# A change to a kernel

A Trainium2 kernel in raw Bass for eight cores. Each change is traced through the code before it is run; then its result is given, and at the end why.

## The inputs

From the reference program:

~~~python
kernel_name = 'mk_sandwich_d1_jaxref_1024_47e4a7'
def setup_inputs(seed: int = 0):
    np.random.seed(seed)
    _w = jnp.asarray
    def _L0_attn_setup():
        import jax, jax.numpy as jnp
        import numpy as np
        DIM = 1024
        HEADS = 16
        DIM_HEAD = 64
        B, S = (4, 2048)
        key = jax.random.key(seed)
        ks = jax.random.split(key, 6)
        sd = 1.0 / np.sqrt(DIM)
        return {'latents': jax.random.normal(ks[0], (B, S, DIM), dtype=jnp.float32), 'ln_gamma': jnp.ones((DIM,), dtype=jnp.float32), 'ln_beta': jnp.zeros((DIM,), dtype=jnp.float32), 'Wq': jax.random.normal(ks[1], (DIM, HEADS * DIM_HEAD), dtype=jnp.float32) * sd, 'Wk': jax.random.normal(ks[2], (DIM, HEADS * DIM_HEAD), dtype=jnp.float32) * sd, 'Wv': jax.random.normal(ks[3], (DIM, HEADS * DIM_HEAD), dtype=jnp.float32) * sd, 'Wo': jax.random.normal(ks[4], (HEADS * DIM_HEAD, DIM), dtype=jnp.float32) * sd}
    _L0_attn_in = _L0_attn_setup()
    def _L0_ffn_setup():
        import jax, jax.numpy as jnp
        import numpy as np
        DIM = 1024
        def _reference_tuple_inner(x, W_r, W_k, W_v, mu_r, mu_k):
            B, T, C = x.shape
            x_prev = jnp.concatenate([jnp.zeros((B, 1, C), x.dtype), x[:, :-1, :]], axis=1)
            xr = mu_r * x + (1.0 - mu_r) * x_prev
            xk = mu_k * x + (1.0 - mu_k) * x_prev
            r = jax.nn.sigmoid(jnp.einsum('btc,dc->btd', xr, W_r))
            k = jnp.einsum('btc,dc->btd', xk, W_k)
            k_act = jnp.square(jax.nn.relu(k))
            out = r * jnp.einsum('btc,dc->btd', k_act, W_v)
            new_state = x[:, -1, :]
            return (out, new_state)
        key = jax.random.key(seed)
        ks = jax.random.split(key, 6)
        B, T, C = (8, 2048, DIM)
        x = jax.random.normal(ks[0], (B, T, C), dtype=jnp.float32)
        s = 1.0 / np.sqrt(C)
        W_r = jax.random.uniform(ks[1], (C, C), jnp.float32, -s, s)
        W_k = jax.random.uniform(ks[2], (C, C), jnp.float32, -s, s)
        W_v = jax.random.uniform(ks[3], (C, C), jnp.float32, -s, s)
        mu_r = jax.random.uniform(ks[4], (C,), jnp.float32)
        mu_k = jax.random.uniform(ks[5], (C,), jnp.float32)
        return {'x': x, 'W_r': W_r, 'W_k': W_k, 'W_v': W_v, 'mu_r': mu_r, 'mu_k': mu_k}
    _L0_ffn_in = _L0_ffn_setup()
    _d = {
        "L0_attn_latents": _L0_attn_in["latents"],
        "L0_attn_ln_gamma": _L0_attn_in["ln_gamma"],
        "L0_attn_ln_beta": _L0_attn_in["ln_beta"],
        "L0_attn_Wq": _L0_attn_in["Wq"],
        "L0_attn_Wk": _L0_attn_in["Wk"],
        "L0_attn_Wv": _L0_attn_in["Wv"],
        "L0_attn_Wo": _L0_attn_in["Wo"],
        "L0_ffn_W_r": _L0_ffn_in["W_r"],
        "L0_ffn_W_k": _L0_ffn_in["W_k"],
        "L0_ffn_W_v": _L0_ffn_in["W_v"],
        "L0_ffn_mu_r": _L0_ffn_in["mu_r"],
        "L0_ffn_mu_k": _L0_ffn_in["mu_k"],
    }
    _x0 = _d["L0_attn_latents"]
    _d["L0_attn_latents"] = jax.random.normal(jax.random.fold_in(jax.random.key(seed), 1), (8, 4096, 1024), dtype=_x0.dtype)
    del _x0
    return _d
~~~

## The kernel

This version passes the check below. Parts that the changes do not touch are left out, as marked.

~~~python
import numpy as np
import concourse.bass as bass
import concourse.mybir as mybir
from concourse.bass_utils import run_bass_kernel_spmd
F32 = mybir.dt.float32
BF16 = mybir.dt.bfloat16
U8 = mybir.dt.uint8
AF = mybir.ActivationFunctionType
ALU = mybir.AluOpType
AX = mybir.AxisListType
EPS = 1e-5
S, D = 4096, 1024
CT = D // 128
NT = S // 128
NCH = S // 512
NP = 8
P1 = 3
P2 = NP - P1
NITEM = NP * 16
NB = NITEM * 8
NU = NITEM * 16
# ... lines 22 to 28 stand in the diff
        return i // 16, i % 16
    j = i - P1 * 16
    return P1 + (j % (2 * P2)) // 2, 2 * (j // (2 * P2)) + j % 2
TAIL_BANKS = 4
LAG_O = 13
def make_groups():
    seq = []
    m = 16
    for p in range(1, P1):
        pend = None
        for ch in range(NCH):
            for is_q in (0, 1):
                seq.append(("kq", p, ch, is_q, m))
                if pend is not None:
                    seq.append(("nrm", pend))
                    pend = None
                if m % 4 == 3:
                    pend = m // 4
                m += 1
# ... lines 48 to 67 stand in the diff
        if c == 0:
            seq += [("gap", 0, n) for n in range(14)]
# ... lines 70 to 80 left out
    groups, slots = [], {}
    for grp in seq:
# ... lines 83 to 91 stand in the diff
        elif kind == "gap":
            parts = (0, 0)
        else:
            parts = ((4, 4), (3, 3, 2))[flip]
# ... lines 96 to 110 left out
GROUPS, SLOTS = make_groups()
REAL = [x for x in GROUPS if x[0] is not None]
KIND_OF = [x[3:] for x in REAL]
G_OF = {x[3:]: x[0] for x in REAL}
TAIL = min(x[0] for x in REAL if x[1] is None)
ENDS = {}
for _x in GROUPS:
    if _x[1] is not None:
        ENDS.setdefault(_x[2], []).append(_x)
ENDS_AT = {x[3:]: x[2] for x in GROUPS if x[1] is not None}
LATE = [x for x in GROUPS if x[1] is None]
def bank_of(g):
    return 7 if g < TAIL else (g - TAIL) % TAIL_BANKS
# ... lines 124 to 149 stand in the diff
    out = []
    if kind == "o":
        t, ec = grp[5:]
# ... lines 153 to 172 left out
        t, ec = grp[5:]
# ... lines 174 to 185 left out
        t, ec = grp[5:]
# ... lines 187 to 193 left out
W_SEQ = []
# ... lines 195 to 206 left out
W_OF, _wn = {}, [0, 0]
for _name, _wc, _buf, _b in W_SEQ:
# ... lines 209 to 215 stand in the diff
    w1_h = nc.dram_tensor("w1", [128, CT * 640], F32, kind="ExternalInput").ap()
    w2a_h = nc.dram_tensor("w2a", [128, CT * 512], F32, kind="ExternalInput").ap()
    w2b_h = nc.dram_tensor("w2b", [128, CT * 1920], F32, kind="ExternalInput").ap()
    wf_h = {n: nc.dram_tensor(n, [128, CT * D], F32, kind="ExternalInput").ap()
# ... lines 220 to 223 left out
    muk_h = nc.dram_tensor("muk", [128, CT], F32, kind="ExternalInput").ap()
    out_h = nc.dram_tensor("out", [S, D], F32, kind="ExternalOutput").ap()
# ... lines 226 to 232 stand in the diff
    def sem(name):
        return nc.alloc_semaphore(name)
    def sems(name, n):
        return [sem(f"{name}{i}") for i in range(n)]
    d_x = sems("d_x", 4)
# ... lines 238 to 240 left out
    d_wb = sem("d_wb")
    d_xt = sem("d_xt")
    d_xs = sems("d_xs", 2)
    d_qs = sems("d_qs", 3)
    d_q = sems("d_q", 3)
# ... lines 246 to 256 stand in the diff
    s_stat = sem("s_stat")
# ... lines 258 to 260 left out
    s_tev = sem("s_tev")
# ... lines 262 to 265 left out
    s_sq = sem("s_sq")
    s_pn = sem("s_pn")
    s_pnr = sem("s_pnr")
    s_rf = sem("s_rf")
    s_prod = sem("s_prod")
    s_root = sem("s_root")
    s_bias = sem("s_bias")
    s_sct = sem("s_sct")
    s_exp = sem("s_exp")
    s_vs = sem("s_vs")
    s_oev = sem("s_oev")
    s_att = sem("s_att")
    s_fmm = sem("s_fmm")
    s_fev = sem("s_fev")
    s_fea = sem("s_fea")
# ... lines 281 to 299 stand in the diff
        return nc.alloc_sbuf_tensor_at(name, [128, cols], dtype, offset=base + offset)
    k1_sb = at("k1_sb", P1 * S, BF16, 0)
# ... lines 302 to 308 left out
    xall_sb = at("xall_sb", NCH * CT * 512, BF16, 49152)
    x_sb = at("x_sb", 4 * D, F32, 114688)
    xa_sb = at("xa_sb", EB * D, BF16, 180224)
    xs_sb = [at("xs0_sb", CT * 512, BF16, 169984), at("xs1_sb", CT * 512, BF16, 161792)]
# ... lines 313 to 315 left out
    rt_sb = at("rt_sb", 4 * D, BF16, 24576)
# ... lines 317 to 323 stand in the diff
    rec_sb = at("rec_sb", 256, F32, o6 + 2048)
    attb_sb = at("attb_sb", 512, BF16, o6 + 3072)
# ... lines 326 to 334 stand in the diff
    qm_sb = at("qm_sb", 32, F32, o6 + 19264)
    rf_sb = at("rf_sb", 80, F32, o6 + 16384)
    gcol = at("gcol", CT, F32, o6 + 16704)
    bcol = at("bcol", CT, F32, o6 + 16736)
    const = at("const", 16, F32, o6 + 19392)
    msk_c, half_c, nhalf_c, ceps2_c = (const[:, 0:4], const[:, 4:9], const[:, 9:10], const[:, 10:11])
# ... lines 341 to 347 stand in the diff
    mv_sb = at("mv_sb", 12, F32, o6 + 19840)
    ve_sb = at("ve_sb", 6, F32, o6 + 19904)
    rs_sb = at("rs_sb", 6, F32, o6 + 19936)
    ps = nc.alloc_psum_tensor("ps", [128, 4096], F32)
# ... lines 352 to 356 left out
    def n_dma(i, k):
        return 16 * (i // k + 1)
    def bank(g, n=512):
        return ps[:, 512 * bank_of(g):512 * bank_of(g) + n]
    def x_chunk(ch, c, n0=0, n=512):
        o = (ch * CT + c) * 512 + n0
        return xall_sb[:, o:o + n]
    def k_at(p, c0, n):
        if p < P1:
            return k1_sb[:, p * S + c0:p * S + c0 + n]
        return k2_sb[:, (p - P1) * S + c0:(p - P1) * S + c0 + n]
# ... lines 368 to 373 left out
    def q_index(p, ch):
        return p * NCH + ch if p < P1 else P1 * NCH + P2 * ch + p - P1
# ... lines 376 to 396 stand in the diff
        if n >= 3:
            e.wait_ge(d_qs[n % 3], n_dma(n - 3, 3))
            e.wait_ge(s_sq, m_of_q(n - 3) + 1)
    def run_sync(e):
        for i in range(NT):
            if i >= 4:
# ... lines 403 to 412 stand in the diff
            if n >= 3:
# ... lines 414 to 417 left out
        def attn_store(i):
            p, q = item_of(i)
# ... lines 420 to 435 stand in the diff
                e.wait_ge(d_at[s], 16 * n // 2)
            if c == 0:
                e.wait_ge(s_vs, ATT_END)
            else:
                e.wait_ge(s_fmm, G_OF[("o", c - 1, 3, 1)] + 1)
            e.dma_start(out=at3_sb[:].rearrange("p (c t) -> p c t", t=512),
                        in_=attn_hbm[:, c * 512:(c + 1) * 512].rearrange("(c p) t -> p c t", p=128)
                        ).then_inc(d_at3, 16)
# ... lines 444 to 450 stand in the diff
            e.dma_start(out=wf_sb[buf][:], in_=wf_hbm[name]).then_inc(d_wl[buf], 16)
        def transposes(c):
# ... lines 453 to 459 stand in the diff
                e.dma_start_transpose(out=xnT_sb[:, k * 528 + 16:k * 528 + 528],
# ... lines 461 to 478 stand in the diff
            if b % 16 == 2 and b >= 18 and b // 16 + 2 < NITEM // 2:
# ... lines 480 to 489 left out
        rest = [n for n in range(len(W_SEQ)) if n in w_at.get(NB + 1, ())]
        attn_store(NITEM - 1)
        at3_load(NCH - 1)
        for n in rest:
# ... lines 494 to 501 stand in the diff
        def rstd(i):
# ... lines 503 to 506 left out
            e.activation(sc, mv_sb[:, 2 * (i % 4) + 1:2 * (i % 4) + 2], AF.Ln, scale=1.0 + EPS,
                         bias=ceps2_c)
            e.drain()
            e.activation(sc, sc, AF.Exp, scale=-0.5).then_inc(s_rstd, 1)
# ... lines 511 to 531 left out
        for ch in range(NCH + 2):
            for t in range(4):
# ... lines 534 to 538 left out
                if ch >= 2:
                    if t < 2:
                        key_or_query(ch - 2, t)
# ... lines 542 to 570 stand in the diff
                n = T_OF[("o", c, t)]
                if ec == 0:
                    wait_t_free(e, n)
# ... lines 574 to 584 stand in the diff
                e.wait_ge(s_fmm, g + 1)
                e.activation(k1r_sb[:, (i % 2) * 512:(i % 2 + 1) * 512], bank(g),
                             AF.Relu).then_inc(s_fea, 1)
    def run_vector(e):
# ... lines 589 to 601 left out
        for i in range(NT + 1):
# ... lines 603 to 610 left out
            if i >= 1:
# ... lines 612 to 615 left out
                e.tensor_scalar(xa_sb[:, (k % EB) * D:(k % EB + 1) * D],
                                x_sb[:, (k % 4) * D:(k % 4 + 1) * D],
                                mv_sb[:, 2 * (k % 4):2 * (k % 4) + 1], rs_sb[:, k % 4:k % 4 + 1],
                                ALU.subtract, ALU.mult).then_inc(s_xa, 1)
# ... lines 620 to 642 stand in the diff
        e.wait_ge(s_pn, 5)
# ... lines 644 to 648 left out
        def emptied(grp):
# ... lines 650 to 652 left out
            if kind == "kq":
# ... lines 654 to 663 left out
                e.tensor_copy(dst, bank(g)).then_inc(s_fev, 1)
            elif kind in ("va", "vb"):
                ch, it = rest
                o = (4 * ch + it) * P2 * 128 + (512 if kind == "vb" else 0)
                n = P2 * 128 - 512 if kind == "vb" else 512
                e.wait_ge(s_fmm, g + 1)
                e.tensor_copy(v2_sb[:, o:o + n], bank(g, n)).then_inc(s_fev, 1)
            elif kind == "nrm":
# ... lines 672 to 685 stand in the diff
                i = 8 * c + f
                if i >= 2:
                    e.wait_ge(s_ksq, i - 1)
                e.wait_ge(s_fmm, g + 1)
                e.tensor_scalar_max(k1r_sb[:, (i % 2) * 512:(i % 2 + 1) * 512], bank(g),
                                    0.0).then_inc(s_fev, 1)
            else:
                c, t, ec = rest
                n = T_OF[(kind, c, t)]
# ... lines 695 to 704 stand in the diff
                                           1.0, bank(g), ALU.add, ALU.mult).then_inc(s_fev, 1)
                else:
                    e.tensor_copy(t_half(n, ec), bank(g)).then_inc(s_fev, 1)
        def half_stats(n, ec, i, k, eps, signal):
            e.drain()
            d = ln[i % 2]
            e.bn_stats(d["st"][:, 6 * ec:6 * ec + 6], t_half(n, ec))
            if ec == 1:
                e.drain()
                e.bn_aggr(d["mv"][k], d["st"])
                e.drain()
                e.tensor_scalar_add(d["ve"][k], d["mv"][k][:, 1:2], eps).then_inc(signal, 1)
        def normed(dst, src, i, k):
            d = ln[i % 2]
            return e.tensor_scalar(dst, src, d["mv"][k][:, 0:1], d["rs"][k], ALU.subtract, ALU.mult)
# ... lines 720 to 733 stand in the diff
                half_stats(T_OF[("o", c, k)], ec, i, 0, EPS, s_a3)
# ... lines 735 to 754 stand in the diff
                normed(xn_sb[i % 2][:], x1[:], i, 1).then_inc(s_xn, 1)
            elif stage == "X":
                e.wait_ge(d_tr[k], 16 * (c + 1))
                if c >= 1:
                    e.wait_ge(s_fmm, G_OF[("r", c - 1, 3, 1)] + 1)
                mixed(xr_sb, mur_c, c, k, s_xr)
            elif stage == "Y":
                if c >= 1:
                    e.wait_ge(s_fmm, G_OF[("k", c - 1, 7)] + 1)
                mixed(xk_sb, muk_c, c, k, s_xk)
            elif stage == "Z":
                e.drain()
                e.tensor_copy(xnT3[:, :, 15:16], xnT3[:, :, 527:528]).then_inc(s_mix, 1)
            elif stage == "vs":
                half_stats(T_OF[("v", c, k)], rest[0], i, 2, 4.0 * EPS, s_a5)
# ... lines 770 to 776 stand in the diff
                if i >= 1:
                    e.wait_ge(s_att, i)
                e.tensor_copy(os_sb[:], ps[:, 6 * 512:7 * 512]).then_inc(s_oev, 1)
            elif step == 1:
                e.drain()
                e.tensor_copy(rec_sb[0:64, :], os_sb[64:128, 256:512])
                e.tensor_copy(rec_sb[64:128, :], os_sb[0:64, 256:512])
                e.drain()
                e.tensor_tensor(rec_sb[:], rec_sb[:], os_sb[:, 256:512], ALU.add)
            elif step in (2, 3):
                e.drain()
                h = rec_sb[:, 128 * (step - 2):128 * (step - 1)]
                e.reciprocal(h, h)
            else:
                e.drain()
                if i >= 2:
# ... lines 793 to 815 stand in the diff
        e.wait_ge(s_id, 1)
        def turn(ch, c):
            n = ch * CT + c
            e.wait_ge(s_xa, 4 * (ch + 1))
            if n >= 3:
                e.wait_ge(s_tev, n - 2)
# ... lines 822 to 846 left out
        def norms(dst):
            for j in range(4):
                mm = e.matmul(dst[32 * j:32 * j + 32, :], onesw[:], sq_sb[:, j * 512:(j + 1) * 512],
# ... lines 850 to 856 stand in the diff
            e.wait_ge(s_sq, 4 * n + 4)
            if n:
                e.wait_ge(s_pnr, n)
            norms(ps[:, 3 * 512:4 * 512]).then_inc(s_pn, 1)
        for ch in range(1, NCH + 2):
# ... lines 862 to 875 left out
        def wait_ready(g):
            kind, *rest = KIND_OF[g]
            if g >= TAIL:
                if g - TAIL < TAIL_BANKS:
                    e.wait_ge(s_exp, NU)
                else:
                    wait_emptied(e, g - TAIL_BANKS)
            elif g >= 1:
# ... lines 884 to 892 stand in the diff
                e.wait_ge(s_rf, rest[0] + 1)
            elif kind != "vb":
# ... lines 895 to 903 left out
                else:
                    e.wait_ge(s_ksq, CT * (c + 1))
        def operands(g, c, j):
            kind, *rest = KIND_OF[g]
            if kind == "kq":
                p, ch, is_q, _ = rest
# ... lines 910 to 921 stand in the diff
            if kind == "k":
                o = c * D + rest[1] * 128 + 32 * j
                return w[:, o:o + 32], xk_sb[:, c * 512:(c + 1) * 512], 512
            _, t, ec = rest
# ... lines 926 to 1001 left out
    def run_gpsimd(e):
# ... lines 1003 to 1009 left out
        e.wait_ge(s_one, 1)
# ... lines 1011 to 1026 stand in the diff
        e.wait_ge(s_const, 1)
        for m in range(2 * NCH):
# ... lines 1029 to 1036 left out
                e.dma_start(out=w2a_sb[:], in_=w2a_h).then_inc(d_w2, 16)
        root(0)
# ... lines 1039 to 1066 stand in the diff
            if stage == "os" and rest[0] == 1:
# ... lines 1068 to 1133 stand in the diff
        block.vector(run_vector)
        block.tensor(run_tensor)
        block.gpsimd(run_gpsimd)
    return nc
def _prep_inputs(L0_attn_latents, L0_attn_ln_gamma, L0_attn_ln_beta, L0_attn_Wq,
# ... lines 1139 to 1142 left out
    cols = lambda a, lo, hi: rows(np.asarray(a)[:, lo * 128:hi * 128]).reshape(128, -1)
    pair = lambda a: a.reshape(D, NP, 2, 2, 32).transpose(0, 1, 3, 2, 4).reshape(D, D)
# ... lines 1145 to 1155 stand in the diff
        "wv": f(rows(np.asarray(L0_ffn_W_v).T).reshape(128, -1)),
# ... lines 1157 to 1164 left out
    B = x.shape[0]
# ... lines 1166 to 1169 left out
~~~

## The check

Each version is built for the chip and then run in the instruction-level simulator with its race detector on. The run must end, and the outputs must be finite and agree with the reference within bounds. A version can fail by a data race, a semaphore race, a deadlock, NaN or inf, wrong values, a read of memory that it has not written, or a refusal by the build. The simulator fills memory that was never written with NaN and refuses most reads of bytes that still belong to an earlier tile.

## Change 1, to the kernel above

~~~diff
--- before.py
+++ after.py
@@ -22,7 +22,7 @@
 SC = 3
 EB = 6
 VLAG = 2
-FB = 16
+FB = 6
 ATT_END = 8 * P1 * 16
 def item_of(i):
     if i < P1 * 16:
@@ -48,20 +48,24 @@
         seq.append(("nrm", pend))
         seq.append(("fin", p))
     pend = None
-    for ch in range(NCH):
-        for r in range(2 * P2):
-            seq.append(("kq", P1 + r % P2, ch, int(r >= P2), m))
-            if pend is not None:
+    for is_q in (0, 1):
+        for ch in range(NCH):
+            for r in range(P2):
+                seq.append(("kq", P1 + r, ch, is_q, m))
+                if pend is not None:
+                    seq.append(("nrm", pend))
+                    pend = None
+                if m % 4 == 3:
+                    pend = m // 4
+                m += 1
+            if not is_q:
+                for it in range(4):
+                    seq.append(("va", ch, it))
+                    seq.append(("vb", ch, it))
+            elif ch % 4 == 3:
                 seq.append(("nrm", pend))
+                seq.append(("fin", P1 + ch // 4))
                 pend = None
-            if m % 4 == 3:
-                pend = m // 4
-            m += 1
-        for it in range(4):
-            seq.append(("va", ch, it))
-            seq.append(("vb", ch, it))
-    seq.append(("nrm", pend))
-    seq.append(("fin", P1))
     tiles = [(t, ec) for t in range(4) for ec in range(2)]
     for c in range(NCH):
         seq += [("o", c, t, ec) for t, ec in tiles]
@@ -83,9 +87,7 @@
         kind = grp[0]
         if kind == "o" and grp[2:] == (0, 0):
             b = max(b, ATT_END + 16 * P2 * (grp[1] + 1) + LAG_O)
-        if kind in ("kq", "va"):
-            parts = (4, 4)
-        elif kind == "vb":
+        if kind == "vb":
             parts = (8,)
         elif kind in ("nrm", "fin"):
             parts = (1,)
@@ -124,26 +126,19 @@
 EV_OF = []
 _n = {"d": 0, "a": 0}
 for _x in REAL:
-    _who = "a" if _x[1] is None and _x[3] in ("o", "r", "k") else "d"
+    _who = "a" if _x[3] == "r" or (_x[1] is None and _x[3] in ("o", "k")) else "d"
     _n[_who] += 1
     EV_OF.append((_who, _n[_who]))
-T_OF, X3_OF, T_KIND, X3_KIND, TH_OF = {}, {}, [], [], {}
+T_OF, T_KIND, T_COUNT = {}, [], []
 for _x in REAL:
-    if _x[3] in ("o", "v", "r") and _x[6] == 0:
-        _tile = _x[3:6]
-        if _x[3] == "r":
-            if _x[1] is None:
-                continue
-            TH_OF[_tile[1:]] = len(TH_OF) + 1
-        T_OF[_tile] = len(T_KIND)
-        T_KIND.append(_tile)
-        if _x[3] != "r":
-            X3_OF[_tile] = len(X3_KIND)
-            X3_KIND.append(_tile)
+    if _x[3] in ("o", "v") and _x[6] == 0:
+        T_OF[_x[3:6]] = len(T_KIND)
+        T_KIND.append(_x[3:6])
+        T_COUNT.append(sum(k[0] == _x[3] for k in T_KIND[(len(T_KIND) - 1) % 4::4]))
 TH_AT = {}
 for _x in REAL:
-    if _x[3] == "r" and _x[6] == 1 and _x[1] is not None:
-        TH_AT.setdefault(2 * _x[2] + 5, []).append(_x[4:6])
+    if _x[3] == "r" and _x[1] is not None:
+        TH_AT.setdefault(2 * _x[2] + 2, []).append(_x)
 def followups(grp):
     kind = grp[3]
     c = grp[4]
@@ -209,7 +204,56 @@
     _wn[_buf] += 1
     W_OF[(_name, _wc)] = (_buf, _wn[_buf])
 def norm_range(p):
-    return (4 * p, 4 * p + 4, 1) if p < P1 else (4 * P1, 4 * NP, P2)
+    if p < P1:
+        return 4 * p, 4 * p + 4
+    return (4 * P1, 4 * P1 + 15) if p == P1 else (4 * P1 + 15, 4 * NP)
+def bias_range(p):
+    if p < P1:
+        return p, 1
+    return P1 + P2 * (p - P1), P2
+def bias_of(i):
+    pair, q = item_of(i)
+    return pair if pair < P1 or q < 8 else pair + P2
+FIN_ALL = ("fin", P1 + 1)
+PRECAST = {34: "wo", 40: "wr", 46: "wk", 52: "wv"}
+XS_END = [G_OF[("vb", ch, 3)] for ch in range(NCH)]
+XS_END += [next(x[0] for x in REAL if x[3] == "kq" and x[4:7] == (NP - 1, ch, 1)) for ch in range(NCH)]
+COST = {"sq": 0.45, "ksq": 0.45, "os": 1.1, "vs": 1.1, "B": 0.9, "C": 0.8, "C2": 1.4, "D": 0.9,
+        "X": 1.05, "Y": 1.05, "Z": 0.3, "E": 0.9}
+def pieces(grp):
+    kind = grp[3]
+    if kind == "kq":
+        return [("sq", grp[7], grp[0])]
+    out = []
+    if kind == "k":
+        out.append(("ksq", grp[4], grp[5]))
+    for what in followups(grp):
+        out.append(what)
+        if what[0] == "C":
+            out.append(("C2",) + what[1:])
+    return out
+def plan_pieces():
+    plan, queue = [], []
+    for b in range(NB + 8):
+        step = (b - 9) % 8 if b >= 9 else 7
+        room = 1.95 - (0.75, 1.1, 1.05, 1.05, 0.55, 0, 0, 0)[step]
+        now = []
+        for grp in ENDS.get(b, ()):
+            if grp[0] is not None and EV_OF[grp[0]][0] == "d":
+                room -= 0.75
+            for what in pieces(grp):
+                if what[0] in ("sq", "ksq"):
+                    now.append(what)
+                    room -= COST[what[0]]
+                else:
+                    queue.append(what)
+        while queue and room >= 0.6 * COST[queue[0][0]]:
+            room -= COST[queue[0][0]]
+            now.append(queue.pop(0))
+        plan.append(now)
+    plan[-1] += queue
+    return plan
+PLAN = plan_pieces()
 def build_nc():
     nc = bass.Bass("TRN2", target_bir_lowering=False)
     x_h = nc.dram_tensor("x", [S, D], F32, kind="ExternalInput").ap()
@@ -226,7 +270,6 @@
     xt_hbm = nc.dram_tensor("xt_h", [NCH * 128, CT * 512], BF16, kind="Internal").ap()
     qt_hbm = nc.dram_tensor("qt_h", [NP * 128, S], BF16, kind="Internal").ap()
     attn_hbm = nc.dram_tensor("attn_h", [D, S], BF16, kind="Internal").ap()
-    x1_hbm = nc.dram_tensor("x1_h", [S, D], F32, kind="Internal").ap()
     xn_hbm = nc.dram_tensor("xn_h", [S, D], BF16, kind="Internal").ap()
     wf_hbm = {n: nc.dram_tensor(n + "_b", [128, CT * D], BF16, kind="Internal").ap()
               for n in ("wo", "wr", "wk", "wv")}
@@ -246,11 +289,11 @@
     d_at = sems("d_at", 2)
     d_at3 = sem("d_at3")
     d_wl = sems("d_wl", 2)
-    d_x3 = sems("d_x3", 2)
-    d_x1w = sems("d_x1w", 2)
+    d_acc = sems("d_acc", 4)
+    d_x1w = sems("d_x1w", 4)
     d_xn = sems("d_xn", 2)
     d_tr = sems("d_tr", CT)
-    d_out = sems("d_out", 2)
+    d_out = sems("d_out", 4)
     s_const = sem("s_const")
     s_one = sem("s_one")
     s_id = sem("s_id")
@@ -281,19 +324,16 @@
     s_a3 = sem("s_a3")
     s_r3 = sem("s_r3")
     s_n3 = sem("s_n3")
-    s_x1 = sem("s_x1")
     s_a4 = sem("s_a4")
     s_r4 = sem("s_r4")
     s_xn = sem("s_xn")
     s_xr = sem("s_xr")
     s_xk = sem("s_xk")
     s_mix = sem("s_mix")
-    s_th = sem("s_th")
     s_ksq = sem("s_ksq")
     s_a5 = sem("s_a5")
     s_r5 = sem("s_r5")
     s_n5 = sem("s_n5")
-    s_res = sem("s_res")
     fence = nc.alloc_sbuf_tensor("fence", [128, 212800], U8)
     base = 16512
     def at(name, cols, dtype, offset):
@@ -317,7 +357,7 @@
     kact_sb = at("kact_sb", CT * 512, BF16, 32768)
     wf_sb = [at("wf0_sb", CT * D, BF16, 131072), at("wf1_sb", CT * D, BF16, 147456)]
     xnT_sb = at("xnT_sb", CT * 528, BF16, 163840)
-    T_sb = [at("T0_sb", D, F32, 172288), at("T1_sb", D, F32, 40960)]
+    T_sb = [at(f"T{i}_sb", D, F32, o) for i, o in enumerate((172288, 40960, 45056, 192512 + 7168))]
     k1r_sb = at("k1r_sb", 2 * 512, BF16, 176384)
     o6 = 192512
     os_sb = at("os_sb", 512, F32, o6)
@@ -326,9 +366,8 @@
     q_sb = at("q_sb", 3 * 512, BF16, o6 + 4096)
     qst_sb = at("qst_sb", 3 * 512, BF16, o6 + 7168)
     sq_sb = at("sq_sb", 4 * 512, BF16, o6 + 10240)
-    x3_sb = [at("x30_sb", D, F32, 45056), at("x31_sb", D, F32, o6 + 7168)]
     xn_sb = [at("xn0_sb", D, BF16, o6 + 11264), at("xn1_sb", D, BF16, o6 + 14336)]
-    tmp_sb = at("tmp_sb", 512, F32, o6 + 16384)
+    tmp_sb = at("tmp_sb", 1024, BF16, o6 + 16384)
     ident_sb = at("ident_sb", 128, BF16, o6 + 18432)
     onesw = at("onesw", 32, BF16, o6 + 18688)
     ones_f = at("ones_f", 128, F32, o6 + 18752)
@@ -341,7 +380,7 @@
     km_sb = at("km_sb", 10, F32, o6 + 19456)
     prod_sb = at("prod_sb", 5, F32, o6 + 19520)
     root_sb = at("root_sb", 5, F32, o6 + 19552)
-    bias_cols = at("bias_cols", NP, F32, o6 + 19584)
+    bias_cols = at("bias_cols", P1 + 2 * P2, F32, o6 + 19968)
     mur_c = [at("mur_c", CT, F32, o6 + 19616), at("mur1_c", CT, F32, o6 + 19648)]
     muk_c = [at("muk_c", CT, F32, o6 + 19680), at("muk1_c", CT, F32, o6 + 19712)]
     st_sb = at("st_sb", 24, F32, o6 + 19744)
@@ -376,21 +415,20 @@
     def m_of_q(n):
         if n < P1 * NCH:
             return 2 * n + 1
-        return 2 * P1 * NCH + 2 * P2 * ((n - P1 * NCH) // P2) + P2 + (n - P1 * NCH) % P2
+        return 2 * P1 * NCH + P2 * NCH + n - P1 * NCH
     def wait_emptied(e, g):
         who, n = EV_OF[g]
         e.wait_ge(s_fea if who == "a" else s_fev, n)
     def wait_t_free(e, n):
-        if n >= 2:
-            kind, c, t = T_KIND[n - 2]
+        if n >= 4:
+            kind, c, t = T_KIND[n - 4]
             if kind == "o":
-                e.wait_ge(s_x1, 4 * c + t + 1)
-            elif kind == "v":
-                e.wait_ge(s_res, 4 * c + t + 1)
+                e.wait_ge(s_xn, 4 * c + t + 1)
+                e.wait_ge(d_x1w[n % 4], 16 * T_COUNT[n - 4])
             else:
-                e.wait_ge(s_th, TH_OF[(c, t)])
+                e.wait_ge(d_out[n % 4], 16 * T_COUNT[n - 4])
     def t_half(n, ec):
-        return T_sb[n % 2][:, 512 * ec:512 * ec + 512]
+        return T_sb[n % 4][:, 512 * ec:512 * ec + 512]
     def qst_at(n):
         return qst_sb[:, (n % 3) * 512:(n % 3 + 1) * 512]
     def wait_qst_free(e, n):
@@ -403,10 +441,6 @@
                 e.wait_ge(s_xa, i - 3)
             e.dma_start(out=x_sb[:, (i % 4) * D:(i % 4 + 1) * D],
                         in_=x_h[i * 128:(i + 1) * 128, :]).then_inc(d_x[i % 4], 16)
-        for ch in range(NCH):
-            e.wait_ge(s_tev, CT * (ch + 1))
-            e.dma_start(out=xt_hbm[ch * 128:(ch + 1) * 128, :],
-                        in_=xall_sb[:, ch * CT * 512:(ch + 1) * CT * 512]).then_inc(d_xt, 16)
         def q_load(n):
             p, q0 = item_of(2 * n)
             e.wait_ge(d_qs[n % 3], n_dma(n, 3))
@@ -420,16 +454,17 @@
             e.wait_ge(s_att, i + 1)
             e.dma_start(out=attn_hbm[p * 128:(p + 1) * 128, q * 256:(q + 1) * 256],
                         in_=attb_sb[:, (i % 2) * 256:(i % 2 + 1) * 256]).then_inc(d_at[i % 2], 16)
-        def xs_load(ch):
-            if ch == 0:
+        def xs_load(n):
+            if n == 0:
                 e.wait_ge(s_pv, NT)
-            elif ch == 1:
+            elif n == 1:
                 e.wait_ge(s_fmm, G_OF[("fin", P1 - 1)] + 1)
             else:
-                e.wait_ge(s_fmm, G_OF[("vb", ch - 2, 3)] + 1)
+                e.wait_ge(s_fmm, XS_END[n - 2] + 1)
             e.wait_ge(d_xt, 16 * NCH)
-            e.dma_start(out=xs_sb[ch % 2][:], in_=xt_hbm[ch * 128:(ch + 1) * 128, :]
-                        ).then_inc(d_xs[ch % 2], 16)
+            ch = n % NCH
+            e.dma_start(out=xs_sb[n % 2][:], in_=xt_hbm[ch * 128:(ch + 1) * 128, :]
+                        ).then_inc(d_xs[n % 2], 16)
         def at3_load(c):
             n = P1 * 16 + 2 * P2 * (c + 1)
             for s in range(2):
@@ -444,7 +479,7 @@
         def weight_load(n):
             name, wc, buf, before = W_SEQ[n]
             if before is None:
-                wait_emptied(e, G_OF[("fin", P1)])
+                e.wait_ge(s_fmm, (XS_END[NCH - 1] if n == 0 else G_OF[FIN_ALL]) + 1)
                 e.wait_ge(d_wb, 64)
             else:
                 e.wait_ge(s_fmm, before + 1)
@@ -453,7 +488,7 @@
             for s in range(2):
                 e.wait_ge(d_xn[s], 32 * (c + 1))
             if c == 0:
-                wait_emptied(e, G_OF[("fin", P1)])
+                wait_emptied(e, G_OF[FIN_ALL])
             else:
                 e.wait_ge(s_mix, c)
             for k in range(CT):
@@ -461,18 +496,22 @@
                                       in_=xn_hbm[c * 512:(c + 1) * 512, k * 128:(k + 1) * 128]
                                       ).then_inc(d_tr[k], 16)
         xs_at = {FB: 0, ENDS_AT[("fin", P1 - 1)] + 1: 1}
-        for ch in range(2, NCH):
-            xs_at[ENDS_AT[("vb", ch - 2, 3)] + 1] = ch
+        for n in range(2, 2 * NCH):
+            xs_at[ENDS_AT[KIND_OF[XS_END[n - 2]]] + 1] = n
         at3_at = {ATT_END + 16 * P2 * (c + 1) + 7: c for c in range(NCH - 1)}
         w_at = {}
         for n, (_, _, _, before) in enumerate(W_SEQ):
-            b = ENDS_AT[("fin", P1)] + 2 + n if before is None else ENDS_AT.get(KIND_OF[before], NB) + 1
+            b = ENDS_AT[FIN_ALL] + 2 + n if before is None else ENDS_AT.get(KIND_OF[before], NB) + 1
             w_at.setdefault(b, []).append(n)
         tr_at = {ENDS_AT[("gap", 0, 2)] + 2: 0}
         for c in range(1, NCH - 1):
             tr_at[ENDS_AT[("k", c - 1, 6)] + 2] = c
         for n in range(3):
             q_load(n)
+        for ch in range(NCH):
+            e.wait_ge(s_tev, CT * (ch + 1))
+            e.dma_start(out=xt_hbm[ch * 128:(ch + 1) * 128, :],
+                        in_=xall_sb[:, ch * CT * 512:(ch + 1) * CT * 512]).then_inc(d_xt, 16)
         for b in range(NB + 1):
             if b % 8 == 6 and b >= 14:
                 attn_store((b - 14) // 8)
@@ -494,8 +533,8 @@
             if W_SEQ[n][0:2] == ("wr", NCH - 1):
                 transposes(NCH - 1)
             weight_load(n)
-        for s in range(2):
-            e.wait_ge(d_out[s], 16 * NT // 2)
+        for s in range(4):
+            e.wait_ge(d_out[s], 16 * max(T_COUNT[n] for n in range(s, len(T_KIND), 4) if T_KIND[n][0] == "v"))
     def run_scalar(e):
         e.wait_ge(s_const, 1)
         e.wait_ge(d_wc, 64)
@@ -542,29 +581,29 @@
                     else:
                         value(ch - 2, 2 * t - 4)
                         value(ch - 2, 2 * t - 3)
-        def tanh_tile(c, t):
-            n = T_OF[("r", c, t)]
-            wait_emptied(e, G_OF[("r", c, t, 1)])
+        def gate(g, c, t, ec):
             if c >= 1:
-                e.wait_ge(s_fmm, G_OF[("v", c - 1, t, 1)] + 1)
-                wait_emptied(e, G_OF[("v", c - 1, t, 1)])
-            e.activation(rt_sb[:, t * D:(t + 1) * D], T_sb[n % 2][:], AF.Tanh,
-                         scale=0.5).then_inc(s_th, 1)
+                wait_emptied(e, G_OF[("v", c - 1, t, ec)])
+            e.wait_ge(s_fmm, g + 1)
+            e.activation(rt_sb[:, t * D + ec * 512:t * D + ec * 512 + 512], bank(g), AF.Tanh,
+                         scale=0.5).then_inc(s_fea, 1)
         for u in range(NU):
-            for c, t in TH_AT.get(u, ()):
-                tanh_tile(c, t)
+            for g, _, _, _, c, t, ec in TH_AT.get(u, ()):
+                gate(g, c, t, ec)
             if u % 256 == 0 and u // 256 <= P1:
                 e.wait_ge(s_bias, u // 256 + 1)
+            elif u == 16 * (P1 * 16 + 4 * 2 * P2):
+                e.wait_ge(s_bias, P1 + 2)
             if u % 2 == 0 and u >= EB:
                 e.wait_ge(s_vs, (u - EB) // 2 + 1)
             e.wait_ge(s_sct, u + 1)
-            pair = item_of(u // 16)[0]
+            k = bias_of(u // 16)
             e.activation(exp_sb[:, (u % EB) * 1024:(u % EB + 1) * 1024],
                          ps[:, (u % SC) * 1024:(u % SC + 1) * 1024], AF.Exp,
-                         bias=bias_cols[:, pair:pair + 1], scale=0.125).then_inc(s_exp, 1)
+                         bias=bias_cols[:, k:k + 1], scale=0.125).then_inc(s_exp, 1)
         for u in range(NU, NU + 16):
-            for c, t in TH_AT.get(u, ()):
-                tanh_tile(c, t)
+            for g, _, _, _, c, t, ec in TH_AT.get(u, ()):
+                gate(g, c, t, ec)
         for g, _, _, kind, c, *rest in LATE:
             if kind == "o":
                 t, ec = rest
@@ -574,11 +613,7 @@
                 e.wait_ge(s_fmm, g + 1)
                 e.activation(t_half(n, ec), bank(g), AF.Copy).then_inc(s_fea, 1)
             elif kind == "r":
-                t, ec = rest
-                wait_emptied(e, G_OF[("v", c - 1, t, ec)])
-                e.wait_ge(s_fmm, g + 1)
-                e.activation(rt_sb[:, t * D + ec * 512:t * D + ec * 512 + 512], bank(g), AF.Tanh,
-                             scale=0.5).then_inc(s_fea, 1)
+                gate(g, c, *rest)
             elif kind == "k":
                 i = 8 * c + rest[0]
                 e.wait_ge(s_ksq, i - 1)
@@ -620,23 +655,26 @@
             if i in (17, 25):
                 norm_column((i - 17) // 8, (i - 17) // 8 + 1).then_inc(s_pnr, 1)
         def fin_parts(p):
-            n0, n1, _ = norm_range(p)
+            n0, n1 = norm_range(p)
             e.drain()
             for j in range(4):
                 op = e.tensor_scalar_mul(rf_sb[:, j:4 * (n1 - n0):4], qm_sb[:, n0:n1], msk_c[:, j:j + 1])
             op.then_inc(s_rf, 1)
         def fin_max(p, src):
-            n0, n1, np_ = norm_range(p)
-            return e.reduce_max(km_sb[:, 0:2 * np_],
-                                src[:, 0:4 * (n1 - n0)].rearrange("p (c r) -> p r c", r=2 * np_),
-                                axis=AX.X)
+            if p < P1:
+                return e.reduce_max(km_sb[:, 0:2], src[:, 0:16].rearrange("p (c r) -> p r c", r=2), axis=AX.X)
+            nk = P2 * NCH if p == P1 else 0
+            if nk:
+                e.reduce_max(km_sb[:, 0:P2], src[:, 0:nk].rearrange("p (c r) -> p r c", r=P2), axis=AX.X)
+            return e.reduce_max(km_sb[:, P2:2 * P2],
+                                src[:, nk:nk + 4 * P2].rearrange("p (c r) -> p r c", r=P2), axis=AX.X)
         def fin_bias(p):
-            np_ = norm_range(p)[2]
+            k, n = bias_range(p)
             e.drain()
-            e.scalar_tensor_tensor(prod_sb[:, 0:np_], km_sb[:, 0:np_], 1.0 / 64.0,
-                                   km_sb[:, np_:2 * np_], ALU.mult, ALU.mult).then_inc(s_prod, 1)
+            e.scalar_tensor_tensor(prod_sb[:, 0:n], km_sb[:, 0:n], 1.0 / 64.0,
+                                   km_sb[:, n:2 * n], ALU.mult, ALU.mult).then_inc(s_prod, 1)
             e.wait_ge(s_root, p + 1)
-            e.tensor_scalar_mul(bias_cols[:, p:p + np_], root_sb[:, 0:np_], -1.0).then_inc(s_bias, 1)
+            e.tensor_scalar_mul(bias_cols[:, k:k + n], root_sb[:, 0:n], -1.0).then_inc(s_bias, 1)
         norm_column(2, 3).then_inc(s_pnr, 1)
         norm_column(3, 4).then_inc(s_pnr, 1)
         fin_parts(0)
@@ -672,14 +710,14 @@
                 n = rest[0]
                 e.wait_ge(s_fmm, g + 1)
                 e.reduce_max(qm_sb[:, n:n + 1], bank(g), axis=AX.X).then_inc(s_fev, 1)
-                for p in range(1, P1 + 1):
+                for p in range(1, P1 + 2):
                     if norm_range(p)[1] == n + 1:
                         fin_parts(p)
             elif kind == "fin":
                 e.wait_ge(s_fmm, g + 1)
                 fin_max(rest[0], bank(g)).then_inc(s_fev, 1)
                 fin_bias(rest[0])
-                if rest[0] == P1:
+                if rest[0] == P1 + 1:
                     e.memset(xnT3[:, :, 15:16], 0.0)
             elif kind == "k":
                 c, f = rest
@@ -695,10 +733,7 @@
                 if ec == 0:
                     wait_t_free(e, n)
                 if kind == "v":
-                    if (c, t) in TH_OF:
-                        e.wait_ge(s_th, TH_OF[(c, t)])
-                    else:
-                        wait_emptied(e, G_OF[("r", c, t, 1)])
+                    wait_emptied(e, G_OF[("r", c, t, ec)])
                 e.wait_ge(s_fmm, g + 1)
                 if kind == "v":
                     e.scalar_tensor_tensor(t_half(n, ec), rt_sb[:, t * D + ec * 512:t * D + ec * 512 + 512],
@@ -720,14 +755,34 @@
         def mixed(dst, mu, c, k, signal):
             x = xnT3[:, k, 16:528]
             xp = xnT3[:, k, 15:527]
+            tmp = tmp_sb[:, (k % 2) * 512:(k % 2 + 1) * 512]
             e.drain()
-            e.tensor_scalar_mul(tmp_sb[:], xp, mu[1][:, k:k + 1])
+            e.tensor_scalar_mul(tmp, xp, mu[1][:, k:k + 1])
             e.drain()
-            e.scalar_tensor_tensor(dst[:, k * 512:(k + 1) * 512], x, mu[0][:, k:k + 1], tmp_sb[:],
+            e.scalar_tensor_tensor(dst[:, k * 512:(k + 1) * 512], x, mu[0][:, k:k + 1], tmp,
                                    ALU.mult, ALU.add).then_inc(signal, 1)
-        def behind(stage, c, k, *rest):
+        def behind(stage, c, k=0, *rest):
             i = 4 * c + k
-            if stage == "os":
+            if stage == "sq":
+                m, g = c, k
+                p, ch, is_q = KIND_OF[g][1:4]
+                src = qst_at(q_index(p, ch)) if is_q else k_at(p, ch * 512, 512)
+                if m >= 2 * NCH + 4:
+                    e.wait_ge(s_fmm, G_OF[("nrm", m // 4 - 1)] + 1)
+                else:
+                    e.wait_ge(s_pn, m // 4)
+                wait_emptied(e, g)
+                e.tensor_tensor(sq_sb[:, (m % 4) * 512:(m % 4 + 1) * 512], src, src,
+                                ALU.mult).then_inc(s_sq, 1)
+            elif stage == "ksq":
+                f = k
+                i = 8 * c + f
+                k1 = k1r_sb[:, (i % 2) * 512:(i % 2 + 1) * 512]
+                if c >= 1:
+                    e.wait_ge(s_fmm, G_OF[("v", c - 1, 3, 1)] + 1)
+                wait_emptied(e, G_OF[("k", c, f)])
+                e.tensor_tensor(kact_sb[:, f * 512:(f + 1) * 512], k1, k1, ALU.mult).then_inc(s_ksq, 1)
+            elif stage == "os":
                 ec = rest[0]
                 g = G_OF[("o", c, k, ec)]
                 wait_emptied(e, g)
@@ -735,20 +790,22 @@
             elif stage == "B":
                 n = T_OF[("o", c, k)]
                 e.wait_ge(s_r3, i + 1)
-                normed(T_sb[n % 2][:], T_sb[n % 2][:], i, 0).then_inc(s_n3, 1)
-            elif stage == "C":
-                x1 = x3_sb[X3_OF[("o", c, k)] % 2]
+                normed(T_sb[n % 4][:], T_sb[n % 4][:], i, 0).then_inc(s_n3, 1)
+            elif stage in ("C", "C2"):
+                n = T_OF[("o", c, k)]
+                x1 = T_sb[n % 4]
                 d = ln[i % 2]
+                half = 0 if stage == "C" else 1
                 e.drain()
-                e.wait_ge(s_x1, i + 1)
-                for half in range(2):
-                    e.bn_stats(d["st"][:, 6 * half:6 * half + 6], x1[:, 512 * half:512 * half + 512])
-                e.drain()
-                e.bn_aggr(d["mv"][1], d["st"])
-                e.drain()
-                e.tensor_scalar_add(d["ve"][1], d["mv"][1][:, 1:2], EPS).then_inc(s_a4, 1)
+                e.wait_ge(d_acc[n % 4], 16 * T_COUNT[n])
+                e.bn_stats(d["st"][:, 6 * half:6 * half + 6], x1[:, 512 * half:512 * half + 512])
+                if half:
+                    e.drain()
+                    e.bn_aggr(d["mv"][1], d["st"])
+                    e.drain()
+                    e.tensor_scalar_add(d["ve"][1], d["mv"][1][:, 1:2], EPS).then_inc(s_a4, 1)
             elif stage == "D":
-                x1 = x3_sb[X3_OF[("o", c, k)] % 2]
+                x1 = T_sb[T_OF[("o", c, k)] % 4]
                 if i >= 2:
                     e.wait_ge(d_xn[i % 2], n_dma(i - 2, 2))
                 e.wait_ge(s_r4, i + 1)
@@ -770,7 +827,7 @@
             else:
                 n = T_OF[("v", c, k)]
                 e.wait_ge(s_r5, i + 1)
-                normed(T_sb[n % 2][:], T_sb[n % 2][:], i, 2).then_inc(s_n5, 1)
+                normed(T_sb[n % 4][:], T_sb[n % 4][:], i, 2).then_inc(s_n5, 1)
         def attention(i, step):
             if step == 0:
                 e.wait_ge(s_vs, 8 * (i + 1))
@@ -793,23 +850,19 @@
                     e.wait_ge(d_at[i % 2], n_dma(i - 2, 2))
                 e.tensor_tensor(attb_sb[:, (i % 2) * 256:(i % 2 + 1) * 256], os_sb[:, 0:256], rec_sb[:],
                                 ALU.mult).then_inc(s_att, 1)
-        for b in range(NB + 6):
+        for b in range(NB + 8):
             step = (b - 9) % 8
-            if b >= 9 and step == 0:
+            if 9 <= b < 9 + 8 * NITEM and step == 0:
                 attention((b - 9) // 8, 0)
             for grp in ENDS.get(b, ()):
                 emptied(grp)
-            if b >= 9 and 1 <= step <= 4:
+            if 9 < b < 9 + 8 * NITEM and 1 <= step <= 4:
                 attention((b - 9) // 8, step)
-            for grp in ENDS.get(b, ()):
-                for what in followups(grp)[:1]:
-                    behind(*what)
-            for grp in ENDS.get(b - 1, ()):
-                for what in followups(grp)[1:]:
-                    behind(*what)
+            for what in PLAN[b]:
+                behind(*what)
         for grp in LATE:
             emptied(grp)
-            for what in followups(grp):
+            for what in pieces(grp):
                 behind(*what)
     def run_tensor(e):
         e.wait_ge(s_const, 1)
@@ -850,7 +903,7 @@
                               start=True, stop=True, tile_position=(0, 32 * j))
             return mm
         def fin(dst, p):
-            n0, n1, _ = norm_range(p)
+            n0, n1 = norm_range(p)
             return e.matmul(dst[:, 0:4 * (n1 - n0)], ones_f[:], rf_sb[:, 0:4 * (n1 - n0)],
                             start=True, stop=True)
         def pre_norms(n):
@@ -884,9 +937,11 @@
                 wait_emptied(e, g - 1)
             if kind == "kq" or kind == "va":
                 e.wait_ge(d_w2, 64)
-                if kind == "va" or rest[0] >= P1:
-                    ch = rest[1] if kind == "kq" else rest[0]
-                    e.wait_ge(d_xs[ch % 2], n_dma(ch, 2))
+                if kind == "va":
+                    e.wait_ge(d_xs[rest[0] % 2], n_dma(rest[0], 2))
+                elif rest[0] >= P1:
+                    n = rest[1] + NCH * rest[2]
+                    e.wait_ge(d_xs[n % 2], n_dma(n, 2))
             elif kind == "nrm":
                 e.wait_ge(s_sq, 4 * rest[0] + 4)
             elif kind == "fin":
@@ -910,12 +965,12 @@
                 if p < P1:
                     o = (2 * (p - 1) + is_q) * D + c * 128 + 32 * j
                     return w2a_sb[:, o:o + 32], x_chunk(ch, c), 512
-                o = (is_q * P2 + p - P1) * D + c * 128 + 32 * j
+                o = is_q * (P2 * D + CT * P2 * 128) + (p - P1) * D + c * 128 + 32 * j
                 return w2b_sb[:, o:o + 32], xs_sb[ch % 2][:, c * 512:(c + 1) * 512], 512
             if kind in ("va", "vb"):
                 ch, it = rest
                 xo = c * 512 + it * 128 + 32 * j
-                o = 2 * P2 * D + c * P2 * 128 + (512 if kind == "vb" else 0)
+                o = P2 * D + c * P2 * 128 + (512 if kind == "vb" else 0)
                 n = P2 * 128 - 512 if kind == "vb" else 512
                 return xs_sb[ch % 2][:, xo:xo + 32], w2b_sb[:, o:o + n], n
             w = wf_sb[W_OF[("w" + kind, rest[0])][0]]
@@ -1011,16 +1066,14 @@
         e.affine_select(ident_sb[:], ident_sb[:], [[-1, 128]], ALU.is_equal, 0.0, base=0,
                         channel_multiplier=1).then_inc(s_id, 1)
         def square(m, src):
-            if m >= 4 and m < 2 * NCH + 4:
+            if m >= 4:
                 e.wait_ge(s_pn, m // 4)
-            elif m >= 4:
-                e.wait_ge(s_fmm, G_OF[("nrm", m // 4 - 1)] + 1)
             e.tensor_tensor(sq_sb[:, (m % 4) * 512:(m % 4 + 1) * 512], src, src, ALU.mult).then_inc(s_sq, 1)
         def q_store(n, p, ch):
             e.dma_start(out=qt_hbm[p * 128:(p + 1) * 128, ch * 512:(ch + 1) * 512],
                         in_=qst_at(n)).then_inc(d_qs[n % 3], 16)
         def root(p):
-            np_ = norm_range(p)[2]
+            np_ = bias_range(p)[1]
             e.wait_ge(s_prod, p + 1)
             e.tensor_tensor(root_sb[:, 0:np_], prod_sb[:, 0:np_], half_c[:, 0:np_],
                             ALU.pow).then_inc(s_root, 1)
@@ -1039,28 +1092,6 @@
         for k in range(3):
             e.dma_start(out=w2b_sb[:, k * 5 * D:(k + 1) * 5 * D],
                         in_=w2b_h[:, k * 5 * D:(k + 1) * 5 * D]).then_inc(d_w2, 16)
-        for n in ("wo", "wr", "wk", "wv"):
-            e.dma_start(out=wf_hbm[n], in_=wf_h[n]).then_inc(d_wb, 16)
-        def x3_load(n):
-            kind, c, t = X3_KIND[n]
-            i = 4 * c + t
-            if n < 2:
-                e.wait_ge(s_vs, ATT_END)
-                wait_emptied(e, G_OF[("fin", P1)])
-            else:
-                k2, c2, t2 = X3_KIND[n - 2]
-                j = 4 * c2 + t2
-                if k2 == "o":
-                    e.wait_ge(s_xn, j + 1)
-                    e.wait_ge(d_x1w[j % 2], n_dma(j, 2))
-                else:
-                    e.wait_ge(d_out[j % 2], n_dma(j, 2))
-            if kind == "o":
-                src = x_h
-            else:
-                src = x1_hbm
-                e.wait_ge(d_x1w[i % 2], n_dma(i, 2))
-            e.dma_start(out=x3_sb[n % 2][:], in_=src[i * 128:(i + 1) * 128, :]).then_inc(d_x3[n % 2], 16)
         def behind(stage, c, k, *rest):
             i = 4 * c + k
             d = ln[i % 2]
@@ -1068,66 +1099,44 @@
                 e.wait_ge(s_a3, i + 1)
                 e.tensor_tensor(d["rs"][0], d["ve"][0], nhalf_c, ALU.pow).then_inc(s_r3, 1)
             elif stage == "B":
-                n = X3_OF[("o", c, k)]
-                e.wait_ge(d_x3[n % 2], n_dma(n, 2))
+                n = T_OF[("o", c, k)]
                 e.wait_ge(s_n3, i + 1)
-                e.tensor_tensor(x3_sb[n % 2][:], T_sb[T_OF[("o", c, k)] % 2][:], x3_sb[n % 2][:],
-                                ALU.add).then_inc(s_x1, 1)
-                e.wait_ge(s_x1, i + 1)
-                e.dma_start(out=x1_hbm[i * 128:(i + 1) * 128, :], in_=x3_sb[n % 2][:]
-                            ).then_inc(d_x1w[i % 2], 16)
+                e.dma_start(out=T_sb[n % 4][:], in_=x_h[i * 128:(i + 1) * 128, :], accum_op=ALU.add
+                            ).then_inc(d_acc[n % 4], 16)
             elif stage == "C":
+                n = T_OF[("o", c, k)]
                 e.wait_ge(s_a4, i + 1)
                 e.tensor_tensor(d["rs"][1], d["ve"][1], nhalf_c, ALU.pow).then_inc(s_r4, 1)
+                e.wait_ge(d_acc[n % 4], 16 * T_COUNT[n])
+                e.dma_start(out=out_h[i * 128:(i + 1) * 128, :], in_=T_sb[n % 4][:]
+                            ).then_inc(d_x1w[n % 4], 16)
             elif stage == "D":
                 e.wait_ge(s_xn, i + 1)
                 e.dma_start(out=xn_hbm[i * 128:(i + 1) * 128, :], in_=xn_sb[i % 2][:]
                             ).then_inc(d_xn[i % 2], 16)
-                return X3_OF[("o", c, k)] + 2
             elif stage == "vs" and rest[0] == 1:
                 e.wait_ge(s_a5, i + 1)
                 e.tensor_tensor(d["rs"][2], d["ve"][2], nhalf_c, ALU.pow).then_inc(s_r5, 1)
             elif stage == "E":
-                n = X3_OF[("v", c, k)]
-                e.wait_ge(d_x3[n % 2], n_dma(n, 2))
+                n, o = T_OF[("v", c, k)], T_OF[("o", c, k)]
+                e.wait_ge(d_x1w[o % 4], 16 * T_COUNT[o])
                 e.wait_ge(s_n5, i + 1)
-                e.tensor_tensor(x3_sb[n % 2][:], T_sb[T_OF[("v", c, k)] % 2][:], x3_sb[n % 2][:],
-                                ALU.add).then_inc(s_res, 1)
-                e.wait_ge(s_res, i + 1)
-                e.dma_start(out=out_h[i * 128:(i + 1) * 128, :], in_=x3_sb[n % 2][:]
-                            ).then_inc(d_out[i % 2], 16)
-                return n + 2
-            return None
-        due = []
+                e.dma_start(out=out_h[i * 128:(i + 1) * 128, :], in_=T_sb[n % 4][:], accum_op=ALU.add
+                            ).then_inc(d_out[n % 4], 16)
         for grp in GROUPS:
             g, _, _, kind, *rest = grp
-            for n in due:
-                x3_load(n)
-            due = []
             if kind == "kq":
                 p, ch, is_q, m = rest
-                wait_emptied(e, g)
                 if is_q:
-                    square(m, qst_at(q_index(p, ch)))
+                    wait_emptied(e, g)
                     q_store(q_index(p, ch), p, ch)
-                else:
-                    square(m, k_at(p, ch * 512, 512))
+                if m in PRECAST:
+                    n = PRECAST[m]
+                    e.dma_start(out=wf_hbm[n], in_=wf_h[n]).then_inc(d_wb, 16)
             elif kind == "fin":
                 root(rest[0])
-                if rest[0] == P1:
-                    due = [0, 1]
-            elif kind == "k":
-                c, f = rest
-                i = 8 * c + f
-                wait_emptied(e, g)
-                if c >= 1:
-                    e.wait_ge(s_fmm, G_OF[("v", c - 1, 3, 1)] + 1)
-                k1 = k1r_sb[:, (i % 2) * 512:(i % 2 + 1) * 512]
-                e.tensor_tensor(kact_sb[:, f * 512:(f + 1) * 512], k1, k1, ALU.mult).then_inc(s_ksq, 1)
             for what in followups(grp):
-                n = behind(*what)
-                if n is not None and n < len(X3_KIND):
-                    due.append(n)
+                behind(*what)
     with nc.Block() as block:
         block.sync(run_sync)
         block.scalar(run_scalar)
@@ -1145,11 +1154,11 @@
     wq, wk, wv = np.asarray(L0_attn_Wq), np.asarray(L0_attn_Wk), pair(np.asarray(L0_attn_Wv))
     wo = pair(np.asarray(L0_attn_Wo).T).T
     w2 = [cols(w, p, p + 1) for p in range(1, P1) for w in (wk, wq)]
-    w3 = [cols(w, p, p + 1) for w in (wk, wq) for p in range(P1, NP)]
+    w3 = [[cols(w, p, p + 1) for p in range(P1, NP)] for w in (wk, wq)]
     com = {
         "w1": f(np.concatenate([cols(wk, 0, 1), cols(wq, 0, 1), cols(wv, 0, P1)], axis=1)),
         "w2a": f(np.concatenate(w2, axis=1)),
-        "w2b": f(np.concatenate(w3 + [cols(wv, P1, NP)], axis=1)),
+        "w2b": f(np.concatenate(w3[0] + [cols(wv, P1, NP)] + w3[1], axis=1)),
         "wo": f(rows(wo).reshape(128, -1)),
         "wr": f(rows(np.asarray(L0_ffn_W_r).T).reshape(128, -1)),
         "wk": f(rows(np.asarray(L0_ffn_W_k).T).reshape(128, -1)),
~~~

### Trace

1. The hunks in order.
- `FB` 16→6; late pairs run all k and v, then all q, with two fins.
- `kq`/`va` use the flipped parts.
- `r` is emptied by ScalarE (`s_fea`); T becomes a ring of four.
- `norm_range` changes; `bias_range`, `PRECAST`, `XS_END` and `PLAN` are new.
- `x1_hbm`, `x3_sb`, `s_x1`, `s_th`, `s_res` go; `d_acc` comes; `d_x1w` and `d_out` have four entries.
- `bias_cols` grows to 13, `tmp_sb` becomes bf16, xs is loaded 16 times, squares move to VectorE.
- Residual adds become accumulating DMAs; `w2b` is reordered to k, v, q.

2. Space. `T_sb` sits at 172288, 40960, 45056 and 199680, 4096 bytes each. Slot 0 ends at 176384, where `k1r_sb` starts; slot 2 ends at 49152, where `xall_sb` starts; slot 3 ends at o6+11264, where `xn0_sb` starts. `bias_cols` takes 13·4 = 52 bytes from o6+19968, after `rs_sb` ends at o6+19960. The end is 192512+20020 = 212532, under the 212800 of `fence`. It fits.

3. Numbering. m = 48..87 are k and 88..127 are q. `m_of_q(24)` gives 48+40+0 = 88; `m_of_q(63)` gives 127. At q chunk 3, m reaches 107 and nrm 26 closes, so `(12, 27)` gives 60 columns, 40 k plus 20 q; `fin_max` splits at `nk` = 40. The second fin covers 27..31, 20 columns, and keeps `km_sb[:, 0:P2]`. `bias_of` moves q≥8 to columns 8..12, as `bias_range(4)` does. Item 88 is the first late item with q=8, and u = 16·88 waits for `s_bias` 5; five fins produce 5. The arithmetic agrees.

4. Is the first late fin in time for u = 768, at block 384? If flip alternates, averaging 2.5 blocks: from 6, 32 kq take 80, eight nrm and two fin give 96; 40 k, 32 va, 32 vb and ten nrm add 222, giving 318; 20 q and five nrm add 55, near 374. That is about ten blocks early. The line that sets flip is left out, so this is an estimate.

5. xs ring. `n = rest[1] + NCH * rest[2]` gives 0..15, with parity equal to `ch % 2`. Load 2 waits for vb(0,3), load 8 for vb(6,3), load 10 for the last q of chunk 0. PE waits `n_dma(n, 2)`. Each load waits for the previous reader of its buffer.

6. Weights. `w2b` columns: k 0..5119, v 5120..10239, q from 10240. If it starts at 131072 (that line is left out), q starts at byte 151552, beyond wf0's end at 147456. Weight load 0 waits `XS_END[NCH - 1]`, the last vb, and the rest wait for the final fin. `_prep_inputs` concatenates `w3[0]`, v, `w3[1]`, matching both `operands` offsets.

7. Can VectorE block on its own square? At m = 4j, `sq` waits nrm j-1, which follows kq 4j in `seq`. That nrm needs kq 4j emptied and squares below 4j. In the vector loop `emptied(grp)` and attention step 0 both precede `PLAN[b]`, so PE can go on. m = 16 waits `s_pn` 4, which requires GpSimd's 16 increments of `s_sq`; the change of incrementer is ordered. `wait_qst_free` needs the square of q n-3, which `plan_pieces` places at once, never in the queue.

8. ScalarE gates. `TH_AT` is 2b+2. At u = 2b+2, ScalarE waits the r ending at b. PE's vs at that block lags by `VLAG`, and scores three ahead need at most exp values already issued. `rt_sb` reuse is closed by `wait_emptied(e, G_OF[("v", c - 1, t, ec)])`, and v waits for r through `s_fea`. `emptied` must skip r now; its skipping line is left out, but the unchanged code already passes late ScalarE groups through it.

9. T ring. Tile n waits for tile n-4: an o by `s_xn` and `d_x1w[n%4]`, a v by `d_out[n%4]`, the two DMA semaphores at 16·`T_COUNT`. Each o tile increments `d_acc` and `d_x1w` of its slot once; each v increments `d_out` once. Per-slot counts by kind match.

10. Does the delayed queue hold back something that VectorE itself waits for? `s_xn` of tile n-4 comes from D. One phase of o costs 8·1.1 + 4·(0.9+2.2+0.9) = 24.8 over about 18 blocks with room near 1.05 each, so a lag of six or so blocks. The four-tile distance is at least twelve groups, about 30 blocks. The 14 gaps give another 28 blocks before r(0). The order of followups is left out, but the room suffices on these figures.

11. Residual. GpSimd waits `s_n3` and then issues the accumulate into T; C waits `d_acc`. The Trainium skill's DMA page allows accumulate from GpSimd only, and warns that nothing holds the bytes between its read and write. Into T, VectorE does nothing before `d_acc`. Into `out_h`, E first waits `d_x1w[o % 4]` for that tile's x1 store. Both accumulates stand alone on their bytes.

12. C2 and D. C and C2 stay adjacent in the FIFO, and only `sq`/`ksq` may jump the queue; neither touches `d["st"]`. D and the store both only read T, and reuse waits for both.

13. T slot 3 covers `qst_sb` and 1 KiB of `sq_sb`. The squares were consumed by nrm before the last fin, which VectorE awaited. The last three q stores (61..63) read `qst_sb`; VectorE does not wait on their `d_qs` before writing tile 3. Is that a race? The stores precede tile 0's accumulate on the GpSimd queue. The DMA page of the Trainium skill says that when a later descriptor of one queue on one engine completes, earlier ones there have finished reading. C of tile 0 waits `d_acc[0]`, and D of tile 3 is needed near gap 2, so C of tile 0 probably precedes o(0,3,0) on VectorE. The followup lines that would prove it are left out, so this remains open. In the earlier version, `x31_sb` lay on the same bytes and its load by GpSimd had no printed `d_qs` wait either.

14. Small places. `tmp_sb` keeps its 2048 bytes and alternates halves with drains. `kact_sb` waits for v(c-1,3,1). The final wait covers all four `d_out`. Block 1029, the last attention step, lies inside `NB + 8`.

15. Forecast: no certain failure appears. The riskiest access is the first write of T slot 3 over `qst_sb`, ordered, if at all, by `e.wait_ge(d_acc[n % 4], 16 * T_COUNT[n])` of tile 0; a data race there comes first among possible faults, then a deadlock from the piece plan. A pass is the more likely result.

Verdict before the run: it passes the check (chance of passing: 66 in 100).

### Result

The version passed the check.

## Why change 1 passed

A near version deadlocked:

~~~text
DeadlockException: Deadlock detected!
simulate(): machine quiescent with 5 timeline(s) still parked — deadlock:
  Core 0: DVE waits for PE, PE waits for DVE.
  Core 0: DVE is stuck at I-8320 (EventSemaphore, just before kernel.py:707): s_fmm (Sem168) is 180 and must be >= 181. PE I-32099 (Matmult, kernel.py:897) would add 1, but comes 4 instructions after I-32095, where PE is stuck; 283 more instructions would add to it.
  Core 0: PE is stuck at I-32095 (EventSemaphore, just before kernel.py:897): s_sq (Sem156) is 107 and must be >= 108. DVE I-8341 (TensorTensor, kernel.py:770) would add 1, but comes 21 instructions after I-8320, where DVE is stuck; 20 more instructions would add to it.
[cut]
~~~

From that version to this one:

~~~diff
--- before.py
+++ after.py
@@ -238,9 +238,14 @@
         step = (b - 9) % 8 if b >= 9 else 7
         room = 1.95 - (0.75, 1.1, 1.05, 1.05, 0.55, 0, 0, 0)[step]
+        now = []
         for grp in ENDS.get(b, ()):
             if grp[0] is not None and EV_OF[grp[0]][0] == "d":
                 room -= 0.75
-            queue += pieces(grp)
-        now = []
+            for what in pieces(grp):
+                if what[0] in ("sq", "ksq"):
+                    now.append(what)
+                    room -= COST[what[0]]
+                else:
+                    queue.append(what)
         while queue and room >= 0.6 * COST[queue[0][0]]:
             room -= COST[queue[0][0]]
~~~

VectorE both makes the squares that a norm needs and waits for that norm. On PE, "nrm" waits `e.wait_ge(s_sq, 4 * rest[0] + 4)`; on VectorE `emptied` waits `e.wait_ge(s_fmm, g + 1)` for it. So all four squares must stand before that emptying in VectorE's order.

The norm in the message is nrm 26: after q chunk 3 `seq.append(("nrm", pend))` follows kq 107 with no kq between. It is g = 180: 158 kq, va, vb and fin groups and 22 norms precede it, which fits `s_fmm` 180 of 181. PE lacks `s_sq` 108 = 4·26+4.

In the near version `queue += pieces(grp)` put "sq" under the room test. At an attention step of 1.1 the room is 1.95 − 1.1 − 0.75 = 0.10, below 0.6·0.45 = 0.27, so a square could slip into the next block, where `emptied` comes before `PLAN[b]`. Square 107 (I-8341) came 21 instructions after the wait I-8320: a cycle. Only the room test can hold a queued piece past its own block, and the diff exempts "sq" and "ksq" from it; the block's step is not printed.

In the passing version `if what[0] in ("sq", "ksq"):` with `now.append(what)` puts the square into `PLAN[b]` of kq 107's own block, before the norm is emptied. The ordering rule comes from the code; the message shows the cycle.

On a chip. No chip run of this version is shown, and a pass in the simulator leaves that open.

The trace in hindsight. The forecast was right. Step 7 came nearest: it cites that `plan_pieces` places squares at once, but for `wait_qst_free`, not for the norm's `s_sq` wait that deadlocked the near version.

Step 7 is false: "which follows kq 4j in `seq`". At m = 108 nrm 26 follows kq 107 and precedes kq 108; likewise nrm 7 before kq 32 and nrm 11 before kq 48.

Step 6 is false: "the rest wait for the final fin". Loads whose `before` is set wait `e.wait_ge(s_fmm, before + 1)`.

Steps 4, 6, 8, 10 and 13 rest partly on left-out lines or estimates. The pass settles step 13's race and step 10's deadlock doubt for the simulator only.

To carry over. When work that another engine waits for moves into a budgeted queue on an in-order engine, check that each deferred piece still precedes every wait on that engine that depends on it, especially where producer and consumer groups stand next to each other.
